# Placement of the attention layer-norm steps among the expert pairs on the Vector engine in the first feed-forward pass

A Trainium2 kernel in raw Bass, reviewed for correctness before it was run.

## The reference

~~~python
import numpy as np
import jax
import jax.numpy as jnp
def _softmax(x, axis=-1):
    return jax.nn.softmax(x, axis=axis)
def _gelu(x):
    return jax.nn.gelu(x, approximate=True)
def _silu(x):
    return jax.nn.silu(x)
def _sigmoid(x):
    return jax.nn.sigmoid(x)
def _layernorm(x, axis=-1, eps=1e-05):
    m = jnp.mean(x, axis=axis, keepdims=True)
    v = jnp.var(x, axis=axis, keepdims=True)
    return (x - m) / jnp.sqrt(v + eps)
def _scatter_add(tgt, idx, src, axis=0):
    return tgt.at[idx].add(src)
def _segment_sum(src, seg, n):
    return jax.ops.segment_sum(src, seg, n)
kernel_name = 'mk_macaron_d1_jaxref_r8_086dac'
def setup_inputs(seed: int=0):
    np.random.seed(seed)
    _w = jnp.asarray
    def _L0_attn_setup():
        import math
        import jax, jax.numpy as jnp
        import numpy as np
        NHEAD = 16
        HEAD_DIM = 64
        D_MODEL = 128
        B, T = (2, 512)
        def _cosformer(x, Wq, bq, Wk, bk, Wv, bv, Wo, bo):
            Bsz, Tlen, _ = x.shape
            H, dh = (NHEAD, HEAD_DIM)
            Q = (x @ Wq + bq).reshape(Bsz, Tlen, H, dh)
            K = (x @ Wk + bk).reshape(Bsz, Tlen, H, dh)
            V = (x @ Wv + bv).reshape(Bsz, Tlen, H, dh)
            Qp = jax.nn.relu(Q)
            Kp = jax.nn.relu(K)
            angles = math.pi / (2.0 * Tlen) * jnp.arange(Tlen, dtype=jnp.float32)
            cosw = jnp.cos(angles)[None, :, None, None]
            sinw = jnp.sin(angles)[None, :, None, None]
            Qc, Qs = (Qp * cosw, Qp * sinw)
            Kc, Ks = (Kp * cosw, Kp * sinw)
            tm = lambda a: jnp.moveaxis(a, 1, 0)
            Qc, Qs, Kc, Ks, Vt = (tm(Qc), tm(Qs), tm(Kc), tm(Ks), tm(V))
            S0 = jnp.zeros((Bsz, H, dh, dh), dtype=x.dtype)
            z0 = jnp.zeros((Bsz, H, dh), dtype=x.dtype)
            def step(carry, inp):
                S_cos, S_sin, z_cos, z_sin = carry
                qc, qs, kc, ks_, v = inp
                S_cos = S_cos + kc[..., :, None] * v[..., None, :]
                S_sin = S_sin + ks_[..., :, None] * v[..., None, :]
                z_cos = z_cos + kc
                z_sin = z_sin + ks_
                num = jnp.einsum('bhi,bhij->bhj', qc, S_cos) + jnp.einsum('bhi,bhij->bhj', qs, S_sin)
                den = jnp.sum(qc * z_cos + qs * z_sin, axis=-1)
                den = jnp.maximum(den, 1e-06)[..., None]
                return ((S_cos, S_sin, z_cos, z_sin), num / den)
            _, out = jax.lax.scan(step, (S0, S0, z0, z0), (Qc, Qs, Kc, Ks, Vt))
            out = jnp.moveaxis(out, 0, 1).reshape(Bsz, Tlen, H * dh)
            return out @ Wo + bo
        key = jax.random.key(seed)
        ks = jax.random.split(key, 9)
        HD = NHEAD * HEAD_DIM
        s_in = 1.0 / math.sqrt(D_MODEL)
        s_out = 1.0 / math.sqrt(HD)
        return {'x': jax.random.normal(ks[0], (B, T, D_MODEL), dtype=jnp.float32), 'Wq': jax.random.normal(ks[1], (D_MODEL, HD), dtype=jnp.float32) * s_in, 'bq': jnp.zeros((HD,), dtype=jnp.float32), 'Wk': jax.random.normal(ks[2], (D_MODEL, HD), dtype=jnp.float32) * s_in, 'bk': jnp.zeros((HD,), dtype=jnp.float32), 'Wv': jax.random.normal(ks[3], (D_MODEL, HD), dtype=jnp.float32) * s_in, 'bv': jnp.zeros((HD,), dtype=jnp.float32), 'Wo': jax.random.normal(ks[4], (HD, D_MODEL), dtype=jnp.float32) * s_out, 'bo': jnp.zeros((D_MODEL,), dtype=jnp.float32)}
    _L0_attn_in = _L0_attn_setup()
    def _L0_ffn_setup():
        import jax, jax.numpy as jnp
        import numpy as np
        B, S, H, E, K, I = (4, 256, 128, 8, 2, 512)
        GATE_EPS = 1e-06
        LN_EPS = 1e-05
        key = jax.random.key(seed)
        k0, k1, k2, k3 = jax.random.split(key, 4)
        x = jax.random.normal(k0, (B, S, H), jnp.float32)
        gate_w = jax.random.normal(k1, (E, H), jnp.float32) * np.float32(np.sqrt(2.0 / (H + E)))
        expert_bias = jnp.zeros((E,), jnp.float32)
        w_up = jax.random.normal(k2, (E, I, H), jnp.float32) * np.float32(np.sqrt(2.0 / (H + I)))
        w_down = jax.random.normal(k3, (E, H, I), jnp.float32) * np.float32(np.sqrt(2.0 / (H + I)))
        return {'x': x, 'gate_w': gate_w, 'expert_bias': expert_bias, 'w_up': w_up, 'w_down': w_down}
    _L0_ffn_in = _L0_ffn_setup()
    _d = {'L0_attn_x': _L0_attn_in['x'], 'L0_attn_Wq': _L0_attn_in['Wq'], 'L0_attn_bq': _L0_attn_in['bq'], 'L0_attn_Wk': _L0_attn_in['Wk'], 'L0_attn_bk': _L0_attn_in['bk'], 'L0_attn_Wv': _L0_attn_in['Wv'], 'L0_attn_bv': _L0_attn_in['bv'], 'L0_attn_Wo': _L0_attn_in['Wo'], 'L0_attn_bo': _L0_attn_in['bo'], 'L0_ffn_gate_w': _L0_ffn_in['gate_w'], 'L0_ffn_expert_bias': _L0_ffn_in['expert_bias'], 'L0_ffn_w_up': _L0_ffn_in['w_up'], 'L0_ffn_w_down': _L0_ffn_in['w_down']}
    _x0 = _d['L0_attn_x']
    _d['L0_attn_x'] = jax.random.normal(jax.random.fold_in(jax.random.key(seed), 1), (4, 1024, 128), dtype=_x0.dtype)
    del _x0
    return _d
def reference(L0_attn_x, L0_attn_Wq, L0_attn_bq, L0_attn_Wk, L0_attn_bk, L0_attn_Wv, L0_attn_bv, L0_attn_Wo, L0_attn_bo, L0_ffn_gate_w, L0_ffn_expert_bias, L0_ffn_w_up, L0_ffn_w_down):
    def _L0_attn_ref(x, Wq, bq, Wk, bk, Wv, bv, Wo, bo):
        import math
        import jax, jax.numpy as jnp
        import numpy as np
        NHEAD = 16
        HEAD_DIM = 64
        D_MODEL = 128
        B, T = (2, 512)
        def _cosformer(x, Wq, bq, Wk, bk, Wv, bv, Wo, bo):
            Bsz, Tlen, _ = x.shape
            H, dh = (NHEAD, HEAD_DIM)
            Q = (x @ Wq + bq).reshape(Bsz, Tlen, H, dh)
            K = (x @ Wk + bk).reshape(Bsz, Tlen, H, dh)
            V = (x @ Wv + bv).reshape(Bsz, Tlen, H, dh)
            Qp = jax.nn.relu(Q)
            Kp = jax.nn.relu(K)
            angles = math.pi / (2.0 * Tlen) * jnp.arange(Tlen, dtype=jnp.float32)
            cosw = jnp.cos(angles)[None, :, None, None]
            sinw = jnp.sin(angles)[None, :, None, None]
            Qc, Qs = (Qp * cosw, Qp * sinw)
            Kc, Ks = (Kp * cosw, Kp * sinw)
            tm = lambda a: jnp.moveaxis(a, 1, 0)
            Qc, Qs, Kc, Ks, Vt = (tm(Qc), tm(Qs), tm(Kc), tm(Ks), tm(V))
            S0 = jnp.zeros((Bsz, H, dh, dh), dtype=x.dtype)
            z0 = jnp.zeros((Bsz, H, dh), dtype=x.dtype)
            def step(carry, inp):
                S_cos, S_sin, z_cos, z_sin = carry
                qc, qs, kc, ks_, v = inp
                S_cos = S_cos + kc[..., :, None] * v[..., None, :]
                S_sin = S_sin + ks_[..., :, None] * v[..., None, :]
                z_cos = z_cos + kc
                z_sin = z_sin + ks_
                num = jnp.einsum('bhi,bhij->bhj', qc, S_cos) + jnp.einsum('bhi,bhij->bhj', qs, S_sin)
                den = jnp.sum(qc * z_cos + qs * z_sin, axis=-1)
                den = jnp.maximum(den, 1e-06)[..., None]
                return ((S_cos, S_sin, z_cos, z_sin), num / den)
            _, out = jax.lax.scan(step, (S0, S0, z0, z0), (Qc, Qs, Kc, Ks, Vt))
            out = jnp.moveaxis(out, 0, 1).reshape(Bsz, Tlen, H * dh)
            return out @ Wo + bo
        return _cosformer(x, Wq, bq, Wk, bk, Wv, bv, Wo, bo)
    def _L0_ffn_ref(x, gate_w, expert_bias, w_up, w_down):
        import jax, jax.numpy as jnp
        import numpy as np
        B, S, H, E, K, I = (4, 256, 128, 8, 2, 512)
        GATE_EPS = 1e-06
        LN_EPS = 1e-05
        logits = jnp.einsum('bsh,eh->bse', x, gate_w) + expert_bias
        weights = jax.nn.softmax(logits, axis=-1)
        top_w, top_i = jax.lax.top_k(weights, K)
        top_w = top_w / (jnp.sum(top_w, axis=-1, keepdims=True) + GATE_EPS)
        sparse_w = jnp.sum(jax.nn.one_hot(top_i, E, dtype=weights.dtype) * top_w[..., None], axis=-2)
        out = jnp.zeros_like(x)
        for e in range(E):
            h = jax.nn.gelu(jnp.einsum('bsh,ih->bsi', x, w_up[e]), approximate=False)
            y = jnp.einsum('bsi,hi->bsh', h, w_down[e])
            out = out + sparse_w[..., e:e + 1] * y
        mu = jnp.mean(out, axis=-1, keepdims=True)
        var = jnp.mean(jnp.square(out - mu), axis=-1, keepdims=True)
        out = (out - mu) * jax.lax.rsqrt(var + LN_EPS)
        return out + x
    x = L0_attn_x
    x = x + 0.5 * _L0_ffn_ref(_layernorm(x, axis=-1), L0_ffn_gate_w, L0_ffn_expert_bias, L0_ffn_w_up, L0_ffn_w_down)
    x = x + _L0_attn_ref(_layernorm(x, axis=-1), L0_attn_Wq, L0_attn_bq, L0_attn_Wk, L0_attn_bk, L0_attn_Wv, L0_attn_bv, L0_attn_Wo, L0_attn_bo)
    x = x + 0.5 * _L0_ffn_ref(_layernorm(x, axis=-1), L0_ffn_gate_w, L0_ffn_expert_bias, L0_ffn_w_up, L0_ffn_w_down)
    return x
_drawn_inputs = setup_inputs
def setup_inputs(seed=0):
    import zlib
    import numpy as np
    out = dict(_drawn_inputs(seed))
    spreads = {'L0_attn_bq': (0.0, 0.1),
     'L0_attn_bk': (0.0, 0.1),
     'L0_attn_bv': (0.0, 0.1),
     'L0_attn_bo': (0.0, 0.1),
     'L0_ffn_expert_bias': (0.0, 0.1)}
    factors = {}
    for name, (base, spread) in spreads.items():
        noise = np.random.default_rng([zlib.crc32(name.encode()), seed]).standard_normal(out[name].shape)
        drawn = base * np.exp(spread * noise) if base else spread * noise
        out[name] = jnp.asarray(drawn.astype(out[name].dtype))
    for name, factor in factors.items():
        out[name] = (out[name] * factor).astype(out[name].dtype)
    return out
~~~

## The kernel before

This version failed with a data race:

~~~text
RaceCondition: Single-core race (core 0)
WRITE(var4) without proper synchronization with prior op READ(var4) which is Pool instruction #111, but this WRITE is only synchronized with Pool instructions through #110.
Prior Instruction I-1742 :  PL TensorTensor wait:S[ln_var]>=1 out=[dt.float32@rstdh_set:[[4, 128], [1, 4]]] in=[dt.float32@var4_set:[[4, 128], [1, 4]], dt.float32@minus_half_set:[[32, 128], [1, 4]]] op=AluOpType.pow  update:S[ln_rstd]++1
Current Instruction I-3648 : DVE TensorScalarPtr wait:S[ln_mean]>=2 out=[dt.float32@var4_set:[[4, 128], [1, 4]]] in=[dt.float32@mv_set+1:[[8, 128], [2, 4]], 0.00001, 4] op0=AluOpType.add reverse0=False op1=AluOpType.mult reverse1=False apply_transpose=False is_tensor_scalar_addr=False is_scalar_tensor_tensor=False is_tensor_tensor_scan=False negate_second_output=False  update:S[ln_var]++1
~~~

Parts that the change does not touch are left out, as marked.

~~~python
from contextlib import ExitStack
import numpy as np
import concourse.bass as bass
from concourse import mybir
P = 128
B, T, D = 4, 1024, 128
NTOK = B * T
NTILE = NTOK // P
TPB = 4
BLK = TPB * P
NBLK = NTOK // BLK
E, I, TOPK = 8, 512, 2
CH = I // P
SLOTS = 40 * P
NPAIR = SLOTS // (2 * P)
PAIR = 2
NP = CH // PAIR
NPB = E * NP
H, DH = 16, 64
HD = H * DH
NHP = HD // P
VZ = DH + 1
UPB = T // BLK
LN_EPS, GATE_EPS, DEN_EPS = 1e-5, 1e-6, 1e-6
# ... lines 25 to 27 left out
ALU = mybir.AluOpType
ACT = mybir.ActivationFunctionType
AX_X = mybir.AxisListType.X
RMAX = bass.bass_isa.ReduceOp.max
CORE = 2.0 ** -23
ONE = 2.0 ** 14
FEATURE = 2.0 ** -19
BIAS_ONE = 2.0 ** 11
XSCALE = 4096.0
W_UP, W_DOWN, W_QKV, W_OUT = range(4)
def constants():
# ... lines 39 to 41 left out
    trig_rows = np.concatenate([np.tile(cos, (DH, 1)), np.tile(sin, (DH, 1))], 0)
# ... lines 43 to 46 left out
    slot_tile = np.tile((np.arange(SLOTS // P) * P).astype(f), (P, 1))
    keep = np.tile((np.arange(E * NTILE // 2) % (NTILE // 2) != 0).astype(f), (P, 1))
    below = (np.arange(P)[:, None] < np.arange(P)[None, :]).astype(f)
    return {
# ... lines 51 to 55 left out
        "c_rank": np.tile(np.arange(E, 0, -1, dtype=f), (P, 1)),
    }
def at_least(eng, sem, value):
    if isinstance(value, int) and value <= 0:
        return
    eng.wait_ge(sem, value)
def build(nc, d):
    with ExitStack() as ctx:
        def sb(name, shape, dt=F32):
            return ctx.enter_context(nc.sbuf_tensor(name, shape, dt))
        def sem(name):
            return ctx.enter_context(nc.semaphore(name))
# ... lines 68 to 189 left out
        bank = [ctx.enter_context(nc.psum_tensor(f"bank{i}", [P, 2, BLK], F32)) for i in range(4)]
# ... lines 191 to 251 left out
        HALF = NTILE // 2
        TPI = 8
# ... lines 254 to 317 left out
        def ln_power(g, r, n):
            g.wait_ge(ln_var, r * NBLK + n + 1)
            nc.gpsimd.tensor_tensor(rstdh[:], var4[:], minus_half[:, 0:TPB], ALU.pow).then_inc(ln_rstd, 1)
        def ln_apply(v, r, n):
            v.wait_ge(ln_rstd, r * NBLK + n + 1)
            v.wait_ge(ln_hi, r * NBLK + n + 1)
# ... lines 324 to 358 left out
        GATE_UNITS = (5, 6)
        GATE_STEPS_OF_UNIT = (0, 2, 3, 4, 6)
        GATE_BEFORE = (0, 1, 3, 5, 7, 9, 11, 13, 15, 17)
        GATE_STEPS = 19
        GATE_PIECES = 10
# ... lines 364 to 424 left out
        ROUTE_STEPS = 15
# ... lines 426 to 481 left out
                g.wait_ge(route_done, i + 1)
                if k == 0:
                    g.wait_ge(xs_zero, 32)
            for t in tiles:
                for choice in range(2):
                    nc.gpsimd.indirect_dma_start(
                        d["xs"][half], bass.IndirectOffsetOnAxis(slot_idx[:, half, choice, t:t + 1], axis=0),
                        xhl[:, half, t, :], None).then_inc(scat[half], 16)
        def add_input(g, i):
            tiles = slice((i % 2) * HALF, (i % 2 + 1) * HALF)
            nc.gpsimd.tensor_tensor(x_tok[:, tiles, :], x_tok[:, tiles, :], xnh[:, tiles, :], ALU.add
                                    ).then_inc(f["x_sum"], 1)
        def gather(g, q):
            i, half = q // 4, (q // 4) % 2
            if q % 4 == 0:
                for slot in range(3):
                    g.wait_ge(out_ys[slot], stored(NPAIR * (i + 1), slot))
            if q > 1:
                g.wait_ge(f["comb_done"], q - 1)
            for t in range(TPB):
                for choice in range(2):
                    at = (q % 4) * TPB + t
                    nc.gpsimd.indirect_dma_start(
                        yg[q % 2][:, t, choice, :], None, d["ys"][half],
                        bass.IndirectOffsetOnAxis(slot_idx[:, half, choice, at:at + 1], axis=0)).then_inc(gath[q % 2], 16)
        def finish_power(g, q):
            g.wait_ge(f["fin_var"], q + 1)
            nc.gpsimd.tensor_tensor(frstdh[:], fvar4[:], minus_half[:, 0:TPB], ALU.pow).then_inc(f["fin_rstd"], 1)
        def combine(v, q):
            tile0 = (q % 8) * TPB
            v.wait_ge(gath[q % 2], 16 * 2 * TPB * (q // 2 + 1))
            for t in range(TPB):
                i = nc.vector.tensor_scalar(zt[:, t, :], yg[q % 2][:, t, 0, :], w12[:, 0, tile0 + t:tile0 + t + 1], None,
                                            ALU.mult)
            i.then_inc(f["comb_mul"], 1)
            v.wait_ge(f["comb_mul"], q + 1)
            for t in range(TPB):
                i = nc.vector.scalar_tensor_tensor(zt[:, t, :], yg[q % 2][:, t, 1, :], w12[:, 1, tile0 + t:tile0 + t + 1],
                                                   zt[:, t, :], ALU.mult, ALU.add)
            i.then_inc(f["comb_done"], 1)
            v.wait_ge(f["comb_done"], q + 1)
            for t in range(TPB):
                i = nc.vector.bn_stats(fst6[:, t, :], zt[:, t, :])
            i.then_inc(f["fin_st"], 1)
            v.wait_ge(f["fin_st"], q + 1)
            for t in range(TPB):
                i = nc.vector.bn_aggr(fmv[:, t, :], fst6[:, t, :])
            i.then_inc(f["fin_ag"], 1)
            v.wait_ge(f["fin_ag"], q + 1)
            nc.vector.tensor_scalar(fvar4[:], fmv[:, :, 1], LN_EPS, 4.0, ALU.add, ALU.mult).then_inc(f["fin_var"], 1)
        def finish_apply(v, q):
            tiles = slice((q % 8) * TPB, (q % 8 + 1) * TPB)
            v.wait_ge(f["fin_rstd"], q + 1)
            for t in range(TPB):
                i = nc.vector.tensor_scalar(zt[:, t, :], zt[:, t, :], fmv[:, t, 0:1], frstdh[:, t:t + 1],
                                            ALU.subtract, ALU.mult)
            i.then_inc(f["fin_z"], 1)
            v.wait_ge(f["fin_z"], q + 1)
            v.wait_ge(f["x_sum"], q // 4 + 1)
            nc.vector.tensor_tensor(x_tok[:, tiles, :], x_tok[:, tiles, :], zt[:], ALU.add).then_inc(f["fin_x"], 1)
        def spread(p, lag):
            return p >= lag and (p - lag) % 4 == 0 and (p - lag) // 4 < NBLK // 2
        PAIRS_AND_MORE = NPAIR + 8
        def ffn_pe(pe, k):
            def turn_in(G):
                pe.wait_ge(in_xs[G % 3], 16 * (G // 3 + 1))
                if G:
                    pe.wait_ge(f["x_copied"], G)
                for part in range(2):
                    for s in range(2):
                        at = (2 * part + s) * P
                        i = nc.tensor.transpose(ps_x[:, at:at + P], xs_in[G % 3][:, s, part * D:(part + 1) * D], ident_h[:])
                i.then_inc(f["x_tr"], 1)
            def up(G, where):
                pe.wait_ge(f["x_copied"], G + 1)
                if G > 1:
                    pe.wait_ge(f["gelu_done"], G - 1)
                for s in range(2):
                    xs = tuple(xs_T[G % 2][:, (2 * part + s) * P:(2 * part + s + 1) * P] for part in range(2))
                    for c in range(CH):
                        at = bass.ds(where[s] + c * P, P)
                        dst = ps_pre[G % 2][:, c // 2, (c % 2) * 2 * P + s * P:(c % 2) * 2 * P + (s + 1) * P]
                        nc.tensor.matmul(dst, wup_hi[:, at], xs[0], start=True, stop=False)
                        nc.tensor.matmul(dst, wup_hi[:, at], xs[1], start=False, stop=False)
                        i = nc.tensor.matmul(dst, wup_lo[:, at], xs[0], start=False, stop=True)
                i.then_inc(f["up_done"], 1)
            def down(G, where):
                pe.wait_ge(f["lo_done"], G + 1)
                if G > 1:
                    pe.wait_ge(f["y_used"], G - 1)
                for s in range(2):
                    dst = ps_y[G % 2][:, s * D:(s + 1) * D]
                    for c in range(CH):
                        at = bass.ds(where[s] + c * D, D)
                        cols = slice((2 * c + s) * P, (2 * c + s + 1) * P)
                        hi, lo = h_hi[G % 4][:, cols], h_lo[G % 4][:, cols]
                        nc.tensor.matmul(dst, hi, flat_dn_hi[:, at], start=(c == 0), stop=False)
                        nc.tensor.matmul(dst, lo, flat_dn_hi[:, at], start=False, stop=False)
                        i = nc.tensor.matmul(dst, hi, flat_dn_lo[:, at], start=False, stop=(c == CH - 1))
                i.then_inc(f["down_done"], 1)
            if k == 0:
                route_product(pe, 0)
                route_product(pe, 1)
                pe.wait_ge(w_dn_ready, 1)
            else:
                ln_transpose(pe, 1, NBLK - 1)
                gate_product(pe, 1, NBLK - 1)
                pe.wait_ge(gate_read, 2 * NBLK)
                route_product(pe, 2)
                route_product(pe, 3)
            for i in (2 * k, 2 * k + 1):
                pe.wait_ge(route_done, i + 1)
                where = {}
                turn_in(NPAIR * i)
                for p in range(PAIRS_AND_MORE if i % 2 else NPAIR + 2):
                    G = NPAIR * i + p
                    if p < NPAIR:
                        where[p] = [pe.value_load(tile_e[0:1, i % 2, 2 * p + s:2 * p + s + 1], min_val=0,
                                                  max_val=(E - 1) * I) for s in range(2)]
                        up(G, where[p])
                    if p < NPAIR - 1:
                        turn_in(G + 1)
                    if 2 <= p < NPAIR + 2:
                        down(G - 2, where[p - 2])
                    if k == 0 and i % 2 and spread(p, 14):
                        if p == 14:
                            pe.wait_ge(route_read, 2)
                        ln_transpose(pe, 0, (p - 14) // 4)
            if k == 0:
                for n in range(NBLK // 2, NBLK):
                    ln_transpose(pe, 0, n)
        def ffn_act(act, k):
            if k:
                ln_copy(act, 1, NBLK - 1)
                for i in (2, 3):
                    split_high(act, i)
                gating_exp(act, 3)
            for i in (2 * k, 2 * k + 1):
                for p in range(PAIRS_AND_MORE if i % 2 else NPAIR):
                    G = NPAIR * i + p
                    if p < NPAIR:
                        act.wait_ge(f["up_done"], G + 1)
                        if G > 1:
                            act.wait_ge(f["lo_done"], G - 1)
                        nc.scalar.activation(h32[G % 2], ps_pre[G % 2][:, :, :].rearrange("p c t -> p (c t)"), ACT.Gelu,
                                             scale=s_pre[:, 0:1]).then_inc(f["gelu_done"], 1)
                        act.wait_ge(f["gelu_done"], G + 1)
                        if G > 3:
                            act.wait_ge(f["down_done"], G - 3)
                        nc.scalar.activation(h_hi[G % 4], h32[G % 2], ACT.Copy, scale=s_h[:, 0:1]
                                             ).then_inc(f["hi_act"], 1)
                    if k == 0 and i % 2 and spread(p, 14):
                        ln_copy(act, 0, (p - 14) // 4)
            if k == 0:
                for n in range(NBLK // 2, NBLK):
                    ln_copy(act, 0, n)
        def ffn_dve(v, k):
            def copy_in(G):
                v.wait_ge(f["x_tr"], G + 1)
                if G > 1:
                    v.wait_ge(f["up_done"], G - 1)
                nc.vector.tensor_copy(xs_T[G % 2], ps_x).then_inc(f["x_copied"], 1)
            def low(G):
                v.wait_ge(f["hi_act"], G + 1)
                nc.vector.scalar_tensor_tensor(h_lo[G % 4], h32[G % 2], s_h[:, 0:1], h_hi[G % 4], ALU.mult, ALU.subtract
                                               ).then_inc(f["lo_done"], 1)
            def take_y(G):
                v.wait_ge(f["down_done"], G + 1)
                if G > 2:
                    v.wait_ge(out_ys[G % 3], 16 * (G // 3))
                nc.vector.tensor_copy(y_sb[G % 3].rearrange("p s f -> p (s f)"), ps_y[G % 2]).then_inc(f["y_used"], 1)
            if k:
                route(v, 2)
                split_low(v, 2)
                v.wait_ge(a["att_x"], NBLK)
                ln_stats(v, 1, NBLK - 1)
                ln_apply(v, 1, NBLK - 1)
                gate_logits(v, 1, NBLK - 1)
                for j in range(GATE_PIECES):
                    gating(v, 3, j)
                route(v, 3)
                split_low(v, 3)
            for i in (2 * k, 2 * k + 1):
                copy_in(NPAIR * i)
                for p in range(PAIRS_AND_MORE if i % 2 else NPAIR + 2):
                    G, q = NPAIR * i + p, 4 * (i - 1)
                    if p < NPAIR - 1:
                        copy_in(G + 1)
                    if 2 <= p < NPAIR + 2:
                        take_y(G - 2)
                    if p < NPAIR:
                        low(G)
                    if i % 2 and spread(p, 9):
                        b = (p - 9) // 4
                        finish_apply(v, q + b)
                        if k == 0:
                            v.wait_ge(f["fin_x"], q + b + 1)
                            ln_stats(v, 0, b)
                    if i % 2 and spread(p, 6):
                        combine(v, q + (p - 6) // 4)
                    if i % 2 and k == 0 and spread(p, 13):
                        ln_apply(v, 0, (p - 13) // 4)
                    if i % 2 and k == 0 and spread(p, 15):
                        ln_low(v, 0, (p - 15) // 4)
            for n in range(NBLK // 2, NBLK):
                q = 8 * k + n
                combine(v, q)
                finish_apply(v, q)
                if k == 0:
                    v.wait_ge(f["fin_x"], q + 1)
                    ln_stats(v, 0, n)
                    ln_apply(v, 0, n)
                    ln_low(v, 0, n)
        def ffn_pool(g, k):
            def finishing(q, power, norm):
                gather(g, q)
                if power is not None:
                    finish_power(g, power)
                if k == 0 and norm is not None:
                    ln_power(g, 0, norm % 8)
            if k:
                ln_power(g, 1, NBLK - 1)
            for i in (2 * k, 2 * k + 1):
                scatter(g, i, range(0, 10))
                if i == 0:
                    reduce_largest(g, 2, 9, 2)
                scatter(g, i, range(10, HALF))
                add_input(g, i)
            q = 8 * k
            finishing(q, None, None)
            finishing(q + 1, q, None)
            finishing(q + 2, q + 1, q)
            finishing(q + 3, q + 2, q + 1)
            for b in (2, 3):
                if b == 3:
                    finish_power(g, q + 3)
                if k == 0:
                    ln_power(g, 0, b)
            finishing(q + 4, None, None)
            finishing(q + 5, q + 4, q + 4)
            finishing(q + 6, q + 5, q + 5)
            finishing(q + 7, q + 6, q + 6)
            finish_power(g, q + 7)
            if k == 0:
                ln_power(g, 0, 7)
        def ffn_sync(sp, k):
            def load(G):
                i, p = divmod(G, NPAIR)
                if p == 0:
                    sp.wait_ge(scat[i % 2], 16 * 2 * HALF * (k + 1))
                if G > 2:
                    sp.wait_ge(f["x_tr"], G - 2)
                rows = d["xs"][i % 2][2 * P * p:2 * P * (p + 1), :]
                sp.dma_start(xs_in[G % 3], rows.rearrange("(s p) f -> p s f", p=P)).then_inc(in_xs[G % 3], 16)
            def store(G):
                i, p = divmod(G, NPAIR)
                sp.wait_ge(f["y_used"], G + 1)
                rows = d["ys"][i % 2][2 * P * p:2 * P * (p + 1), :]
                sp.dma_start(rows.rearrange("(s p) f -> p s f", p=P), y_sb[G % 3]).then_inc(out_ys[G % 3], 16)
            for i in (2 * k, 2 * k + 1):
                if i % 2 == 0:
                    if k == 0:
                        sp.wait_ge(w_dn_ready, 1)
                    for p in range(3):
                        load(NPAIR * i + p)
                for p in range(NPAIR):
                    if p + 3 < NPAIR:
                        load(NPAIR * i + p + 3)
                    elif i % 2 == 0:
                        load(NPAIR * (i + 1) + p + 3 - NPAIR)
                    store(NPAIR * i + p)
            if k:
                rows = d["out"].rearrange("(t p) d -> p t d", p=P)
                for n in range(NBLK):
                    sp.wait_ge(f["fin_x"], 8 + n + 1)
                    tiles = slice(n * TPB, (n + 1) * TPB)
                    sp.dma_start(rows[:, tiles, :], x_tok[:, tiles, :]).then_inc(out_done, 16)
        def last_step(n):
            return NHP * n + NHP - 1
        def run_of(u, hp):
            return s_run[:, bass.ds(u, 1), hp, :].rearrange("p u f -> p (u f)")
        def three(dst, lhs, rhs, first, last):
            nc.tensor.matmul(dst, lhs[0], rhs[0], start=first, stop=False, skip_group_check=True)
            nc.tensor.matmul(dst, lhs[0], rhs[1], start=False, stop=False, skip_group_check=True)
            return nc.tensor.matmul(dst, lhs[1], rhs[0], start=False, stop=last, skip_group_check=True)
        def project_q(pe, n, hp, s, js=range(3)):
            xs = (xT_hi[:, blk_cols(n)], xT_lo[:, blk_cols(n)])
            for j in js:
                if j == 0:
                    at_least(pe, a["k_trig_done"], s)
                elif j == 1:
                    at_least(pe, a["v_lo_done"], s)
                else:
                    pe.wait_ge(a["q_evac"], 3 * s + 1)
                dst = ps_pj[(5 * hp + j) % 2]
                if j < 2:
                    w = tuple(w[:, 2 * hp + j, :, :].rearrange("p g f -> p (g f)") for w in (wq_hi, wq_lo))
                else:
                    w = tuple(w[:, hp * P:(hp + 1) * P] for w in (wk_hi, wk_lo))
                three(dst, w, xs, True, True).then_inc(a["pq_done"], 1)
        def project_tok(pe, n, hp, s, j):
            pe.wait_ge(a["q_evac"], 3 * s + 2 + j)
            dst = ps_pj[(5 * hp + 3 + j) % 2]
            feats = slice(hp * P, (hp + 1) * P)
            w = tuple(w[:, feats] for w in ((wk_hi, wk_lo), (wv_hi, wv_lo))[j])
            nc.tensor.matmul(dst.rearrange("p (c f) -> p c f", c=TPB), bias_one[:],
                             bias_rows[:, j, feats].unsqueeze(1).to_broadcast([P, TPB, P]), start=True, stop=False,
                             skip_group_check=True)
            for c in range(TPB):
                cols = bass.ds(n * BLK + c * P, P)
                i = three(dst[:, c * P:(c + 1) * P], (xT_hi[:, cols], xT_lo[:, cols]), w, False, c == TPB - 1)
            i.then_inc(a[("pk_done", "pv_done")[j]], 1)
        def attention_pe(pe):
            pe.wait_ge(w_att_ready, 1)
            pe.wait_ge(ln_lo, NBLK + 1)
            project_q(pe, 0, 0, 0)
            project_tok(pe, 0, 0, 0, 0)
            project_tok(pe, 0, 0, 0, 1)
            def transpose_out(s):
                pe.wait_ge(a["o32_done"], s + 2)
                for c in range(TPB):
                    i = nc.tensor.transpose(ps_tr[:, c * P:(c + 1) * P],
                                            o32[:, c, :, :].rearrange("p h f -> p (h f)"), ident[:])
                i.then_inc(a["otr_done"], 1)
            def project_out(hp, s):
                pe.wait_ge(a["ot_lo_done"], s + 1)
                for c in range(TPB):
                    o_t = tuple(oT[:, part * BLK + c * P:part * BLK + (c + 1) * P] for part in range(2))
                    i = three(ps_op[:, c * P:(c + 1) * P], o_t, (wo_hi[:, hp, :], wo_lo[:, hp, :]),
                              hp == 0 and c == 0, hp == NHP - 1 and c == TPB - 1)
                i.then_inc(a["op_done"], 1)
            def step_body(n, hp):
                s = NHP * n + hp
                pe.wait_ge(a["q_evac"], 3 * s + 3)
                pe.wait_ge(a["o32_done"], s + 1)
                for c in range(TPB):
                    cols = slice(c * P, (c + 1) * P)
                    for h in range(2):
                        rows = slice(h * DH, (h + 1) * DH)
                        i = nc.tensor.matmul(ps_so[:, h, cols], k_relu[rows, cols], q_relu[h][rows, cols],
                                             start=True, stop=True)
                i.then_inc(a["sc_done"], 1)
                pe.wait_ge(a["v_lo_done"], s + 1)
                pe.wait_ge(a["k_lo_done"], s + 1)
                pe.wait_ge(a["s_ready"], s + 1)
                for h in range(2):
                    for c in range(TPB):
                        at = 2 * c + h
                        i = three(ps_st[:, h, c * VZ:(c + 1) * VZ], tuple(k[:, at * P:(at + 1) * P] for k in (k_hi, k_lo)),
                                  (v_hi[:, at, :], v_lo[:, at, :]), True, True)
                i.then_inc(a["st_done"], 1)
                if hp < NHP - 1:
                    project_q(pe, n, hp + 1, s + 1, (0, 1))
                else:
                    with pe.If(n < NBLK - 1):
                        project_q(pe, after(n), 0, s + 1, (0, 1))
                if hp:
                    if hp == 5:
                        pe.wait_ge(ln_hi, NBLK + n + 1)
                    if hp == 6:
                        pe.wait_ge(gate_read, NBLK + n)
                    transpose_out(s - 1)
                else:
                    with pe.If(n > 0):
                        transpose_out(last_step(before(n)))
                if hp < NHP - 1:
                    project_q(pe, n, hp + 1, s + 1, (2,))
                    project_tok(pe, n, hp + 1, s + 1, 0)
                else:
                    with pe.If(n < NBLK - 1):
                        project_q(pe, after(n), 0, s + 1, (2,))
                        project_tok(pe, after(n), 0, s + 1, 0)
                pe.wait_ge(a["probs_lo_done"], s + 1)
                for h in range(2):
                    for c in range(TPB):
                        at = h * BLK + c * P
                        v_c = (v_hi[:, 2 * c + h, :], v_lo[:, 2 * c + h, :])
                        three(ps_so[:, h, c * VZ:(c + 1) * VZ], tuple(p[:, at:at + P] for p in (probs_hi, probs_lo)),
                              v_c, c == 0, False)
                pe.wait_ge(a["q_lo_done"], s + 1)
                pe.wait_ge(a["s_lo_done"], s + 2)
                for h in range(2):
                    for c in range(TPB):
                        at, z = h * BLK + c * P, (2 * c + h) * VZ
                        i = three(ps_so[:, h, c * VZ:(c + 1) * VZ], tuple(q[:, at:at + P] for q in (q_hi, q_lo)),
                                  tuple(s_[:, z:z + VZ] for s_ in (s_hi, s_lo)), False, c == TPB - 1)
                i.then_inc(a["o_done"], 1)
                if hp < NHP - 1:
                    project_tok(pe, n, hp + 1, s + 1, 1)
                else:
                    with pe.If(n < NBLK - 1):
                        project_tok(pe, after(n), 0, s + 1, 1)
                if hp:
                    if hp == 1:
                        pe.wait_ge(a["att_sum"], n + 1)
                    project_out(hp - 1, s - 1)
                else:
                    with pe.If(n > 0):
                        project_out(NHP - 1, last_step(before(n)))
                if hp == 4:
                    with pe.If(n > 0):
                        ln_transpose(pe, 1, before(n))
# ... lines 884 to 954 left out
        def attention_dve(v):
# ... lines 956 to 1021 left out
            def beside(n, hp):
# ... lines 1023 to 1026 left out
                if hp == 2:
                    with v.If(n > 0):
                        ln_apply(v, 1, before(n))
                if hp in GATE_STEPS_OF_UNIT:
                    for part, unit in enumerate(GATE_UNITS):
# ... lines 1032 to 1095 left out
        TINY = float(2.0 ** -99)
# ... lines 1097 to 1135 left out
        ATT_SETUP_SLOTS = ((0, 0), (0, 2), (0, 4), (0, 6), (0, 10), (0, 12), (0, 14),
                           (1, 0), (1, 6), (1, 8), (1, 10), (1, 12))
        LINKS, LINKS_BEFORE = 10, (0, 0, 0, 0, 0, 16, 17, 18, 19, 20, 22, 28, 33)
# ... lines 1139 to 1193 left out
        TABLES = len(tables)
# ... lines 1195 to 1289 left out
_ORDER = ("x", "wq", "wk", "wv", "wo", "bq2", "bkT", "bk", "bv", "bo", "gate_w", "gbias", "w_up", "w_down")
def kernel(L0_attn_x, L0_attn_Wq, L0_attn_bq, L0_attn_Wk, L0_attn_bk, L0_attn_Wv, L0_attn_bv, L0_attn_Wo, L0_attn_bo,
# ... lines 1292 to 1311 left out
    d = {n: nc.dram_tensor(f"in_{n}", v.shape, mybir.dt.from_np(v.dtype), kind="ExternalInput").ap()
         for n, v in arrays.items()}
    d["xs"] = [nc.dram_tensor(f"xs{i}", (SLOTS, 2 * D), F16, kind="Internal").ap() for i in range(2)]
    d["ys"] = [nc.dram_tensor(f"ys{i}", (SLOTS, D), F32, kind="Internal").ap() for i in range(2)]
    d["out"] = nc.dram_tensor("out_x", (NTOK, D), F32, kind="ExternalOutput").ap()
# ... lines 1317 to 1320 left out
~~~

## The change

While the Vector engine serves the second half of the first feed-forward pass, it also finishes blocks of the first half and starts their attention layer norm. Each block's statistics, normalisation and low-part split are spread over the pair loop with a period of four pairs. The change runs `ln_apply` one pair earlier, at p = 12, 16, 20 and 24. A block is then normalised before the next block's `ln_stats` reuses the single `mv` and `var4` buffers.

~~~diff
--- before.py
+++ after.py
@@ -678,10 +678,10 @@
                             v.wait_ge(f["fin_x"], q + b + 1)
                             ln_stats(v, 0, b)
                     if i % 2 and spread(p, 6):
                         combine(v, q + (p - 6) // 4)
-                    if i % 2 and k == 0 and spread(p, 13):
-                        ln_apply(v, 0, (p - 13) // 4)
+                    if i % 2 and k == 0 and spread(p, 12):
+                        ln_apply(v, 0, (p - 12) // 4)
                     if i % 2 and k == 0 and spread(p, 15):
                         ln_low(v, 0, (p - 15) // 4)
             for n in range(NBLK // 2, NBLK):
                 q = 8 * k + n
~~~

## The check

The check is the build for the chip, then a run in the instruction-level simulator with its race detector on. The run must end, and the outputs must be finite and agree with the reference within bounds. The ways it can end:

A. it passes
B. a data race: two accesses to the same memory (SBUF, PSUM or DRAM) that nothing orders, a PSUM bank conflict among them
C. a semaphore race: a wait that different increments can meet, or an increment or clear that is not ordered with a wait and can change what the wait sees
D. deadlock or hang: instructions wait on each other for ever, whether the build finds the cycle, the simulator stops, or the run times out
E. NaN or inf turns up in an output or on the way
F. wrong values: finite, but they differ from the reference by more than the check allows
G. a read of memory that was never written or still holds another tile's data, or an access out of bounds
H. the build refuses the kernel: no space, an operand or instruction that the hardware rules do not allow, or a check of the builder such as low-precision accumulation
I. the chip stops the program with an error

## The review, before the run

**Slots.** `NPAIR` is 20 and `PAIRS_AND_MORE` is 28, so p runs from 0 to 27. `spread` admits four trips per lag:
- `combine` at 6, 10, 14, 18
- `finish_apply` and `ln_stats` at 9, 13, 17, 21
- `ln_apply` at 12, 16, 20, 24
- `ln_low` at 15, 19, 23, 27

All are inside the loop, so no block is dropped.

**`var4`.** The Vector engine writes it in `ln_stats` and Pool reads it in `ln_power`. The Vector engine learns of that read through `v.wait_ge(ln_rstd, r * NBLK + n + 1)` in `ln_apply`. With lag 13, p = 13 ran `ln_stats(0,1)` before `ln_apply(0,0)`, which is the reported race. Now `ln_apply(0,0)` at 12 precedes `ln_stats(0,1)` at 13, and likewise 16/17 and 20/21. `ln_apply(0,3)` at 24 precedes `ln_stats(0,4)` in the tail loop. The tail runs `ln_stats` then `ln_apply` for each n.

**`mv`.** The old order also let block 1's mean overwrite block 0's before it was used. The new order closes that too. The `fin_z` and `fin_x` waits at p = 13 lie between the read and the overwrite.

**`rstdh`.** Pool writes it after `g.wait_ge(ln_var, ...)`. The increment for block n+1 comes from a Vector instruction after `ln_apply(n)`, so the earlier reads are covered.

**`fvar4`, `frstdh`, `zt`.** `finish_apply(b)` at 9+4b precedes `combine(b+1)` at 10+4b, and its `fin_rstd` wait covers Pool's read of `fvar4`. In pass 0 `fin_x` is awaited before `zt` is reused. Pass 1 has no such wait, but the reader and the next writer of `zt` are in order on one engine.

**Deadlock: can the earlier wait be met?**
- `ln_apply(0,0)` at 12 needs Pool through `gather(2)` (`comb_done` ≥ 1, from p = 6), `finish_power(1)` (`fin_var` ≥ 2, from p = 10) and `ln_power(0)` (`ln_var` ≥ 1, from p = 9).
- Block 1 at 16 needs `comb_done` ≥ 2 (p = 10), `fin_var` ≥ 3 (p = 14) and `ln_var` ≥ 2 (p = 13).
- Block 2 at 20 needs of Pool only `ln_var` ≥ 3 (p = 17) beyond that.
- Block 3 at 24 needs `finish_power(3)`, `fin_var` ≥ 4 (p = 18), and `ln_var` ≥ 4 (p = 21).

Every producer is earlier in Vector order, and Pool never waits on a later step. The least slack is two pairs.

**Tensor and Scalar engines.** `ln_transpose` and `ln_copy` stay at lag 14. Their input now comes from Vector p = 12, which needs Tensor work only through its own p = 12. `ln_low(b)` at 15+4b still precedes `ln_apply(b+1)` at 16+4b. PSUM order is unchanged.

**`xnh` overwrite.** `ln_apply` writes `xn_new`, not the copy Pool's `add_input` reads. `finish_apply` waits `x_sum` ≥ 1 for q 0 to 3 and ≥ 2 for q 4 to 7, earlier in Vector order. The previous block's transposes are covered by the `ln_hi` wait.

**Gathers.** Each adds 8 × 16 = 128 to `gath[q % 2]`, matching `16 * 2 * TPB * (q // 2 + 1)`. `yg` is reused only after `comb_done` ≥ q − 1.

**Second norm round.** The first write of `var4` there follows the wait for `ln_rstd` ≥ 8 in `ln_apply(0,7)`. The `beside` helper applies the previous block at `hp == 2`. The call of its statistics is not shown, but the Tensor side transposes that block at `hp == 4`, which is consistent.

**Shapes and numerics.** No operand, dtype or count changes. The same-engine read-after-write steps shown carry their own waits, as the Trainium skill page "VectorE: DVE Perf Modes" requires.

**Least trust.** Everything after the old failure point: the rest of pass 0, the attention loop with its `If` blocks, and pass 1. The earlier run stopped before reaching them, and parts of them are not shown.

Chances: A 0.73, B 0.12, C 0.02, D 0.04, E 0.01, F 0.05, G 0.01, H 0.01, I 0.01.

Forecast: A

## The result

The version deadlocked.

~~~text
DeadlockException: Deadlock detected!
simulate(): machine quiescent with 47 timeline(s) still parked — deadlock:
  core 0 I-1192: parked on SemWait { wait: SyncWait { sync_type: semaphore, id: 132, ant_name: Some("ln_tr"), wait_mode: sem_ge_imm, wait_value: Some(16), wait_reg: None }, receive_overhead_ns: 8 }
  core 0 I-1193: parked on DeviceAcquire { device: Engine { engine: Activation, component: WAIT_STAGE }, role: OTHER, parts: DeviceParts { mask: 65535, mode: 0 } }
  core 0 I-1195: parked on DeviceAcquire { device: Engine { engine: Activation, component: WAIT_STAGE }, role: OTHER, parts: DeviceParts { mask: 65535, mode: 0 } }
  core 0 I-1197: parked on DeviceAcquire { device: Engine { engine: Activation, component: WAIT_STAGE }, role: OTHER, parts: DeviceParts { mask: 65535, mode: 0 } }
  core 0 I-1199: parked on DeviceAcquire { device: Engine { engine: Activation, component: WAIT_STAGE }, role: OTHER, parts: DeviceParts { mask: 65535, mode: 0 } }
  core 0 I-1201: parked on DeviceAcquire { device: Engine { engine: Activation, component: WAIT_STAGE }, role: OTHER, parts: DeviceParts { mask: 65535, mode: 0 } }
  core 0 I-13870: parked on DeviceAcquire { device: Engine { engine: PE, component: WAIT_STAGE }, role: OTHER, parts: DeviceParts { mask: 65535, mode: 0 } }
  core 0 I-13870: parked on SemWait { wait: SyncWait { sync_type: semaphore, id: 131, ant_name: Some("ln_norm"), wait_mode: sem_ge_imm, wait_value: Some(16), wait_reg: None }, receive_overhead_ns: 29 }
  core 0 I-13871: parked on DeviceAcquire { device: Engine { engine: PE, component: WAIT_STAGE }, role: OTHER, parts: DeviceParts { mask: 65535, mode: 0 } }
  core 0 I-13872: parked on DeviceAcquire { device: Engine { engine: PE, component: WAIT_STAGE }, role: OTHER, parts: DeviceParts { mask: 65535, mode: 0 } }
  core 0 I-13873: parked on DeviceAcquire { device: Engine { engine: PE, component: WAIT_STAGE }, role: OTHER, parts: DeviceParts { mask: 65535, mode: 0 } }
  core 0 I-13875: parked on DeviceAcquire { device: Engine { engine: PE, component: WAIT_STAGE }, role: OTHER, parts: DeviceParts { mask: 65535, mode: 0 } }
  core 0 I-13876: parked on DeviceAcquire { device: Engine { engine: PE, component: WAIT_STAGE }, role: OTHER, parts: DeviceParts { mask: 65535, mode: 0 } }
  core 0 I-13877: parked on DeviceAcquire { device: Engine { engine: PE, component: WAIT_STAGE }, role: OTHER, parts: DeviceParts { mask: 65535, mode: 0 } }
  core 0 I-13878: parked on DeviceAcquire { device: Engine { engine: PE, component: WAIT_STAGE }, role: OTHER, parts: DeviceParts { mask: 65535, mode: 0 } }
[cut]
~~~

## The repair

A later version passed the same check. Against the failing version:

~~~diff
--- before.py
+++ after.py
@@ -504,18 +504,20 @@
                     nc.gpsimd.indirect_dma_start(
                         yg[q % 2][:, t, choice, :], None, d["ys"][half],
                         bass.IndirectOffsetOnAxis(slot_idx[:, half, choice, at:at + 1], axis=0)).then_inc(gath[q % 2], 16)
         def finish_power(g, q):
             g.wait_ge(f["fin_var"], q + 1)
             nc.gpsimd.tensor_tensor(frstdh[:], fvar4[:], minus_half[:, 0:TPB], ALU.pow).then_inc(f["fin_rstd"], 1)
         def combine(v, q):
             tile0 = (q % 8) * TPB
             v.wait_ge(gath[q % 2], 16 * 2 * TPB * (q // 2 + 1))
+            if q:
+                v.wait_ge(f["fin_x"], q)
             for t in range(TPB):
                 i = nc.vector.tensor_scalar(zt[:, t, :], yg[q % 2][:, t, 0, :], w12[:, 0, tile0 + t:tile0 + t + 1], None,
                                             ALU.mult)
             i.then_inc(f["comb_mul"], 1)
             v.wait_ge(f["comb_mul"], q + 1)
             for t in range(TPB):
                 i = nc.vector.scalar_tensor_tensor(zt[:, t, :], yg[q % 2][:, t, 1, :], w12[:, 1, tile0 + t:tile0 + t + 1],
                                                    zt[:, t, :], ALU.mult, ALU.add)
             i.then_inc(f["comb_done"], 1)
@@ -578,22 +580,23 @@
                         nc.tensor.matmul(dst, hi, flat_dn_hi[:, at], start=(c == 0), stop=False)
                         nc.tensor.matmul(dst, lo, flat_dn_hi[:, at], start=False, stop=False)
                         i = nc.tensor.matmul(dst, hi, flat_dn_lo[:, at], start=False, stop=(c == CH - 1))
                 i.then_inc(f["down_done"], 1)
             if k == 0:
                 route_product(pe, 0)
                 route_product(pe, 1)
                 pe.wait_ge(w_dn_ready, 1)
             else:
+                route_product(pe, 2)
+                pe.wait_ge(route_read, 3)
                 ln_transpose(pe, 1, NBLK - 1)
                 gate_product(pe, 1, NBLK - 1)
                 pe.wait_ge(gate_read, 2 * NBLK)
-                route_product(pe, 2)
                 route_product(pe, 3)
             for i in (2 * k, 2 * k + 1):
                 pe.wait_ge(route_done, i + 1)
                 where = {}
                 turn_in(NPAIR * i)
                 for p in range(PAIRS_AND_MORE if i % 2 else NPAIR + 2):
                     G = NPAIR * i + p
                     if p < NPAIR:
                         where[p] = [pe.value_load(tile_e[0:1, i % 2, 2 * p + s:2 * p + s + 1], min_val=0,
@@ -606,21 +609,21 @@
                     if k == 0 and i % 2 and spread(p, 14):
                         if p == 14:
                             pe.wait_ge(route_read, 2)
                         ln_transpose(pe, 0, (p - 14) // 4)
             if k == 0:
                 for n in range(NBLK // 2, NBLK):
                     ln_transpose(pe, 0, n)
         def ffn_act(act, k):
             if k:
+                split_high(act, 2)
                 ln_copy(act, 1, NBLK - 1)
-                for i in (2, 3):
-                    split_high(act, i)
+                split_high(act, 3)
                 gating_exp(act, 3)
             for i in (2 * k, 2 * k + 1):
                 for p in range(PAIRS_AND_MORE if i % 2 else NPAIR):
                     G = NPAIR * i + p
                     if p < NPAIR:
                         act.wait_ge(f["up_done"], G + 1)
                         if G > 1:
                             act.wait_ge(f["lo_done"], G - 1)
                         nc.scalar.activation(h32[G % 2], ps_pre[G % 2][:, :, :].rearrange("p c t -> p (c t)"), ACT.Gelu,
~~~

## Which parts matter

Each of these was run through the same check:

- the repair without its part at lines 513 to 513 (from `for t in range(TPB):`) of the failing version: failed with a data race ("RaceCondition: Single-core race (core 0) / WRITE(zt) without proper synchronization with prior op READ(zt) which is DVE instruction #1940, but this WRITE is only synchronized with DVE instructions through #1939. / Prior Instruction I-5217 : DVE TensorTensor wait:S[x_sum]>=3 out=[dt.float32@x_tok_set:[[4096, 128], [1, 512]]] in=[dt.float32@x_tok_set:[[4096, 128], [1, 512]], dt.float32@zt_set:[[512, 128], [1, 512]]] op=AluOpType.add  update:S[fin_x]++1")
- the repair without its part at lines 590 to 590 (from `route_product(pe, 2)`) of the failing version: failed with a data race ("RaceCondition: Single-core race (core 0) / WRITE(rt_mask) without proper synchronization with prior op READ(rt_mask) which is PE instruction #10632, but this WRITE is only synchronized with PE instructions through #10630. / Prior Instruction I-13903 :  PE Matmult out=[dt.float32@bank3_set+640:[[1024, 128], [1, 128]]] in=[dt.bfloat16@rt_mask_set:[[128, 128], [1, 128]], dt.bfloat16@ones_b_set:[[128, 128], [1, 128]]] start_tensor_calc=True stop_tensor_calc=True tile_size=(128, 128) tile_position=(0, 0)  update:S[route_mm]++1")
- only the part of the repair at lines 513 to 513 (from `for t in range(TPB):`) of the failing version: deadlocked, as before
- only the part of the repair at lines 587 to 587 (from `ln_transpose(pe, 1, NBLK - 1)`) of the failing version: deadlocked, as before
- only the part of the repair at lines 590 to 590 (from `route_product(pe, 2)`) of the failing version: deadlocked, as before
- only the part of the repair at lines 615 to 617 (from `ln_copy(act, 1, NBLK - 1)`) of the failing version: deadlocked, as before

## Why

**The fault.** The cycle lies at the start of the second feed-forward pass (`k` = 1), in lines that the change did not touch. The older version stopped at the `var4` race before it got there. Moving `ln_apply` to lag 12 only let the run continue.

`NBLK` is 8, so by the `r * NBLK + n + 1` pattern round 1, block 7 is value 16. In the attention loop, Vector and Tensor treat only `before(n)`, under `If(n > 0)`. That covers blocks 0 to 6, up to 15. The waits for 16 in the message are therefore the last block's, at the head of pass 1.

The code order there is:
- **Tensor:** `ln_transpose(pe, 1, NBLK - 1)`, `gate_product`, `pe.wait_ge(gate_read, 2 * NBLK)`, then `route_product(pe, 2)`.
- **Scalar:** `ln_copy(act, 1, NBLK - 1)`, then `split_high(act, i)` for 2 and 3.
- **Vector:** `route(v, 2)`, `split_low(v, 2)`, the `att_x` wait, `ln_stats(v, 1, NBLK - 1)`, then `ln_apply(v, 1, NBLK - 1)`.

Tensor stands at `ln_transpose`, parked on `ln_norm` 16. `ln_apply` on Vector is what would raise it. Vector must first finish `route(v, 2)`, whose product comes from `route_product(pe, 2)`, and that is queued behind Tensor's parked instruction. Neither can move. Scalar is parked on `ln_tr` 16, which the stuck transpose would raise.

There is a second cycle behind the first. `split_low(v, 2)` needs `split_high(act, 2)`, which is behind `ln_copy`. That waits on the transpose, which waits on `ln_apply`, which is behind `split_low` on Vector.

**The repair.** Three parts belong to the deadlock's repair:
- Line 587 puts `route_product(pe, 2)` before `ln_transpose`.
- Line 590 drops the old call.
- Lines 615 to 617 put `split_high(act, 2)` before `ln_copy`.

The run with these three and without line 513 decides it. It reached an instruction with `wait:S[x_sum]>=3`. `finish_apply` waits for `q // 4 + 1`, so q is 8 to 11, well inside pass 1. This is a cure, because the queue order changes and no wait is dropped.

With only lines 615 to 617, the Tensor cycle remains and the run deadlocked. With only line 587, it also deadlocked. The old second call then still sits behind `ln_transpose`, so that result fits the Scalar cycle. Line 590 alone deadlocked too. With 590 left out and the rest applied, the run raced on `rt_mask`. That fits a duplicated product that Vector's waits on `route_mm` do not count, so the call has to be moved and not copied.

The added `pe.wait_ge(route_read, 3)` mirrors the `route_read` wait of 2 before pass 0's first `ln_transpose`. It presumably protects the route product's PSUM until Vector has read it. It was not run apart from the moved call.

**Unrelated to the deadlock.** `v.wait_ge(f["fin_x"], q)` in `combine` cures a different fault that the deadlock was hiding. In pass 1 nothing on Vector waits for `fin_x` between `finish_apply` reading `zt` and the next `combine` writing it. The run without this line failed on exactly that race; the line alone still deadlocked.

**Not settled.** The message is cut before any Vector line, so Vector's place in `route(v, 2)` is inferred from code order and the repair. The bodies of `route`, `route_product` and most of `ln_apply` are left out, so what raises `ln_norm` and what `route` waits for are inferred too. The dependence of `split_low` on `split_high` is inferred from names and from the run with line 587 alone. Lines 587 and 590 without 615 to 617 were not run.

## On a chip

Yes: the chip would hang and time out, since each engine would sit at a wait whose increment is queued behind another engine's wait. This rests on the code order and on the Trainium skill's page "Debugging Trainium Hangs", which lists unsatisfiable semaphore waits as a cause of kernel hangs.

## The review in hindsight

The review was right that lag 12 closes the `var4` race; the run went past it into pass 1.

"Every producer is earlier in Vector order, and Pool never waits on a later step" concerns the pass 0 waits listed above it, and the run got past those. The gap is that the deadlock argument stopped there: Tensor's and Scalar's waits were followed through pass 0's lag-14 slots and not through pass 1's opening lines. Pass 1 was named under "Least trust", and D was given 0.04 without those lines being walked.

Setting the printed `if k:` and `else:` branches side by side shows the conflict. Vector calls `route(v, 2)` and `split_low(v, 2)` before `ln_apply(v, 1, NBLK - 1)`. Tensor calls `ln_transpose(pe, 1, NBLK - 1)` before `route_product(pe, 2)`, and Scalar calls `ln_copy` before `split_high`. The paired names alone raise the suspicion.

A second step was also wrong: "Pass 1 has no such wait, but the reader and the next writer of `zt` are in order on one engine." The run without line 513 shows that the detector does not accept program order there. The review had found the spot and excused it. That was not the first failure.

## What to carry to other kernels

When a change removes the first failure, later stages may be about to run for the first time, so trace them as if they were new code. At each phase boundary, write the engines' call orders side by side and look for two producer–consumer pairs that the engines take in opposite order. Moving a producer means deleting the old call too, since a duplicate led to a data race here. Program order on one engine did not satisfy the race detector for a buffer that is read and then rewritten.
